# A change to a kernel

A Trainium2 kernel in raw Bass. Each change is traced through the code before it is run; then its result is given, and at the end why.

## The inputs

The reference program's inputs, by name, type and shape:

~~~text
x: float32 [50000, 128]
src: int32 [25000]
dst: int32 [25000]
edge_attr_128: float32 [25000, 128]
edge_weight: float32 [25000]
L0_gnn_lin_w: float32 [128, 128]
L0_gnn_att_src: float32 [1, 8, 16]
L0_gnn_att_dst: float32 [1, 8, 16]
L0_gnn_gat_bias: float32 [128]
L0_gnn_proj_w: float32 [128, 128]
L0_gnn_proj_b: float32 [128]
L0_gnn_ln_gamma: float32 [128]
L0_gnn_ln_beta: float32 [128]
L1_gnn_globals_g: float32 [1, 128]
L1_gnn_W_e_k: float32 [128, 128]
L1_gnn_W_e_b: float32 [128]
L1_gnn_eps: float32 [1, 1]
L1_gnn_W1: float32 [256, 512]
L1_gnn_b1: float32 [512]
L1_gnn_W2: float32 [512, 128]
L1_gnn_b2: float32 [128]
L2_gnn_factors: float32 [50000, 128]
L2_gnn_Wm: float32 [256, 128]
L2_gnn_bm: float32 [128]
L2_gnn_Wc: float32 [256, 128]
L2_gnn_bc: float32 [128]
L3_gnn_weight: float32 [128, 128]
L3_gnn_bias: float32 [1, 128]
L3_gnn_ln_gamma: float32 [128]
L3_gnn_ln_beta: float32 [128]
~~~

## The kernel

This version passes the check below. Parts that the changes do not touch are left out, as marked.

~~~python
import concourse.bass as bass
from concourse import mybir
from contextlib import ExitStack
F32, I32, BF16 = mybir.dt.float32, mybir.dt.int32, mybir.dt.bfloat16
ALU = mybir.AluOpType
ACT = mybir.ActivationFunctionType
P = 128
D = 128
N, E = 50000, 25000
HEADS, HD = 8, 16
HID = 512
SLOTS = 4
BLK = P * SLOTS
NBLK = 98
NPAD = NBLK * BLK
TILES = 196
EPAD = TILES * P
GROUPS = TILES // SLOTS
SROWS = EPAD + 16
REC = 4
PAD_ROWS = SROWS - EPAD
AW = D + 2 * HEADS
XW = D + 2
LO = 256
# ... lines 25 to 40 left out
def tables(nc):
# ... lines 42 to 62 left out
def prepare(nc, a, w):
    with ExitStack() as c:
        loaded, folded, vec, step = (c.enter_context(nc.semaphore(n)) for n in
                                     ("w_loaded", "w_folded", "w_vec", "w_step"))
        ps = c.enter_context(nc.psum_tensor("w_ps", [P, 4, 512], F32))
# ... lines 68 to 93 left out
        def _(dve):
# ... lines 95 to 97 left out
            for k in range(2):
                nc.vector.tensor_scalar(attm[:, k * HEADS:(k + 1) * HEADS], w["hmask"][:, :], att[:, k:k + 1], None,
                                        ALU.mult).then_inc(vec, 1)
# ... lines 101 to 132 left out
def done(eng, sem, g, before=0):
    eng.wait_ge(sem, g + (AHEAD + 1 - before))
def reused(eng, sem, value):
    if not (isinstance(value, int) and value == 0):
        eng.wait_ge(sem, value)
def pipelined(eng, stages, count, unroll):
    longest = max(lag for _, lag in stages)
    head = longest + unroll
    turns = (count - head) // unroll
    def step(tau, i):
        for stage, lag in stages:
            at = tau - lag
            if i is None:
                if 0 <= at < count:
                    stage(at, at // unroll, at % unroll)
            else:
                stage(i * unroll + at, i + at // unroll, at % unroll)
    for tau in range(head):
        step(tau, None)
    with eng.Fori(0, turns) as i:
        for u in range(unroll):
            step(head + u, i)
    for tau in range(head + turns * unroll, count + longest):
        step(tau, None)
class Phase:
# ... lines 158 to 160 left out
    def sb(self, name, shape, dt=F32):
        return self.ctx.enter_context(self.nc.sbuf_tensor(f"{self.name}_{name}", shape, dt))
    def ps(self, name, shape):
        return self.ctx.enter_context(self.nc.psum_tensor(f"{self.name}_{name}", shape, F32))
    def sem(self, name):
        self.all.append(self.ctx.enter_context(self.nc.semaphore(f"{self.name}_{name}")))
        return self.all[-1]
    def dma(self, w, n):
        first = sum(s in w["dma"] for s in self.all)
# ... lines 170 to 184 left out
        last = nc.tensor.transpose(out[:, j * P:(j + 1) * P], src[:, j, 0:D], ident[:, :])
# ... lines 186 to 188 left out
def stats4(ph, src, st):
    for j in range(SLOTS):
        last = ph.nc.vector.bn_stats(st[:, j, :], src[:, j, 0:D])
    return last
# ... lines 193 to 195 left out
        last = ph.nc.vector.bn_aggr(mv[:, j, :], st[:, j, :])
    return last
def normalise4(nc, out, src, scale, shift, func):
    for j in range(SLOTS):
        last = nc.scalar.activation(out[:, j, 0:D], src[:, j, 0:D], func, bias=shift(j), scale=scale(j))
    return last
def count_keys(nc, a, w, t, s):
    STEPS = TILES // SLOTS
    with ExitStack() as c:
        ph = Phase(nc, c, "H")
# ... lines 206 to 209 left out
        psC, psB = [ph.ps(f"psC{k}", [P, 2, LO]) for k in range(2)], ph.ps("psB", [P, 512])
# ... lines 211 to 235 left out
        def _(dve):
# ... lines 237 to 249 left out
            def hots(g, q, b):
                done(dve, s_cnt, g, 2)
                for k in range(2):
                    for j in range(SLOTS):
                        last = one_hots(nc, s, k, g * SLOTS + j, hi[:, b, k, j, :], lo[:, b, k, j, :])
                last.then_inc(s_hot, 1)
# ... lines 256 to 304 left out
        last = nc.tensor.matmul(table[:, half, :], hi[:, half * P:(half + 1) * P], lo, start=False, stop=True,
                                skip_group_check=True)
    return last
class Places:
    def __init__(self, ph, w, a, t, s, k, table, attributes=None):
        self.ph, self.nc, self.w, self.s, self.k, self.table = ph, ph.nc, w, s, k, table
# ... lines 311 to 316 left out
        self.before, self.earlier = ph.sb("before", [P, 4, PAIR]), ph.sb("earlier", [P, 4, PAIR])
        self.place, self.rec = ph.sb("place", [P, 4, PAIR], I32), ph.sb("prec", [P, 4, PAIR, table.shape[1]])
        self.psC, self.psL = ph.ps("psC", [P, 2, LO]), ph.ps("psL", [P, PAIR, 512])
        self.rows, self.scattered = ph.sems("rows", 4), ph.dma(w, 4)
        self.seeded, self.attached = ph.sem("seeded"), ph.sems("attached", 4)
        self.s_hot, self.s_copy, self.s_count, self.s_look, self.s_pick, self.s_place = ph.step(
            "hot", "copy", "count", "look", "pick", "place")
    def load(self, sp):
        def stage(g, q, m):
            done(sp, self.s_hot, g, 4)
            self.ph.apart(sp)
            for out, row in ((self.krow, self.row), (self.hrow, self.hi_row)):
                sp.dma_start(out[:, m], row[:, bass.ds(g * PAIR * P, PAIR * P)].to_broadcast([P, PAIR * P])).then_inc(self.rows[m], 16)
        return stage
    def attach(self, sp):
        def stage(g, q, m):
            reused(sp, self.scattered[m], q * 16 * PAIR)
            self.ph.apart(sp)
            sp.dma_start(self.rec[:, m, :, REC:], self.attributes[bass.ds(g * PAIR * P, PAIR * P), :].rearrange("(j p) d -> p j d", p=P)
                         ).then_inc(self.attached[m], 16)
        return stage
    def hots(self, dve):
        nc, s, k = self.nc, self.s, self.k
        def stage(g, q, m):
            b = m % 2
            dve.wait_ge(self.rows[m], q * 32 + 32)
            done(dve, self.s_hot, g, 1)
            done(dve, self.s_count, g * PAIR, 3)
            for j in range(PAIR):
                one_hots(nc, s, k, g * PAIR + j, self.hi[:, b, j, :], self.lo[:, b, j, :])
            done(dve, self.s_look, g * PAIR, 3)
            for half in range(2):
                nc.vector.tensor_scalar(self.hot_t[:, b, half, :], self.hrow[:, m], s["iotap"][:, half:half + 1], None, ALU.is_equal)
            done(dve, self.s_place, g, 2)
            for j in range(PAIR):
                last = nc.vector.scalar_tensor_tensor(self.scr[:, b, j, :], self.krow[:, m, j * P:(j + 1) * P],
                                                      s["key"][:, k, 0, bass.ds(g * PAIR + j, 1)], s["tri"][:, 0, :],
                                                      ALU.is_equal, ALU.mult, accum_out=self.before[:, m, j:j + 1])
            last.then_inc(self.s_hot, 1)
        return stage
    def picks(self, dve):
# ... lines 358 to 369 stand in the diff
            nc.vector.tensor_copy(self.rec[:, m, :, 0:REC], s["rec"][:, bass.ds(g * PAIR, PAIR), :]).then_inc(self.s_place, 1)
        return stage
    def copies(self, act, j):
        def stage(g, q, m):
            done(act, self.s_count, g * PAIR + j, 1)
            done(act, self.s_look, g * PAIR + j, 2)
            self.nc.scalar.activation(self.count[:, j], self.psC[:, :, :], ACT.Copy).then_inc(self.s_copy, 1)
# ... lines 377 to 382 left out
        def stage(g, q, m):
            b = m % 2
            done(pe, self.s_hot, g)
            done(pe, self.s_copy, g * PAIR + j)
            count_tile(nc, self.psC, self.hi[:, b, j, :], self.lo[:, b, j, :]).then_inc(self.s_count, 1)
            done(pe, self.s_pick, g * PAIR + j, 2)
            for half in range(2):
                last = nc.tensor.matmul(self.psL[:, j, 0:LO], self.hot_t[:, b, half, j * P:(j + 1) * P],
                                        self.count[:, j, half, :], start=(half == 0), stop=(half == 1))
            last.then_inc(self.s_look, 1)
        return stage
    def scatter(self, pool, limit):
        def stage(g, q, m):
            done(pool, self.s_place, g)
            if self.attributes is not None:
                pool.wait_ge(self.attached[m], q * 16 + 16)
            self.ph.apart(pool)
            for j in range(PAIR):
                self.nc.gpsimd.indirect_dma_start(self.table, bass.IndirectOffsetOnAxis(ap=self.place[:, m, j:j + 1], axis=0),
                                                  self.rec[:, m, j, :], None, bounds_check=limit,
                                                  oob_is_err=True).then_inc(self.scattered[m], 16)
        return stage
    def end(self, pool):
        for m in range(4):
            pool.wait_ge(self.scattered[m], 16 * PAIR * ((NBLK + 3 - m) // 4))
class Permute:
    def __init__(self, ph, w, order, field, table, out):
        self.ph, self.nc, self.order, self.field, self.table, self.out = ph, ph.nc, order, field, table, out
        self.recs, self.index = ph.sb("recs", [P, 4, PAIR, 4]), ph.sb("pindex", [P, 4, PAIR], I32)
        self.rows = ph.sb("prows", [P, 4, PAIR, D])
        self.listed, self.fetched, self.kept = ph.sems("listed", 4), ph.dma(w, 4), ph.sems("kept", 4)
        (self.s_index,) = ph.step("pindex")
    def load(self, sp):
        def stage(g, q, m):
            done(sp, self.s_index, g, 4)
            self.ph.apart(sp)
            sp.dma_start(self.recs[:, m], self.order[bass.ds(g * PAIR * P, PAIR * P), :].rearrange("(j p) f -> p j f", p=P)).then_inc(self.listed[m], 16)
        return stage
    def indices(self, dve):
        def stage(g, q, m):
            dve.wait_ge(self.listed[m], q * 16 + 16)
            reused(dve, self.fetched[m], q * 16 * PAIR)
            self.nc.vector.tensor_copy(self.index[:, m], self.recs[:, m, :, self.field]).then_inc(self.s_index, 1)
        return stage
    def gather(self, pool, limit):
        def stage(g, q, m):
            done(pool, self.s_index, g)
            reused(pool, self.kept[m], q * 16)
            self.ph.apart(pool)
            for j in range(PAIR):
                self.nc.gpsimd.indirect_dma_start(self.rows[:, m, j, :], None, self.table,
                                                  bass.IndirectOffsetOnAxis(ap=self.index[:, m, j:j + 1], axis=0),
                                                  bounds_check=limit, oob_is_err=True).then_inc(self.fetched[m], 16)
        return stage
    def store(self, sp):
        def stage(g, q, m):
            sp.wait_ge(self.fetched[m], (q + 1) * 16 * PAIR)
            self.ph.apart(sp)
            sp.dma_start(self.out[bass.ds(g * PAIR * P, PAIR * P), :].rearrange("(j p) d -> p j d", p=P), self.rows[:, m]).then_inc(self.kept[m], 16)
        return stage
    def end(self, sp, pool=None):
        for m in range(4):
            sp.wait_ge(self.kept[m], 16 * ((NBLK + 3 - m) // 4))
    def end_pool(self, pool):
        for m in range(4):
            pool.wait_ge(self.fetched[m], 16 * PAIR * ((NBLK + 3 - m) // 4))
def attention_inputs(nc, a, w, t, s):
    with ExitStack() as c:
        ph = Phase(nc, c, "A")
        x, st, mv, sd = ph.sb("x", [P, 4, SLOTS, D]), ph.sb("st", [P, 2, SLOTS, 6]), ph.sb("mv", [P, 2, SLOTS, 2]), ph.sb("sd", [P, 2, SLOTS])
        rs, nm = ph.sb("rs", [P, 2, SLOTS]), ph.sb("nm", [P, 2, SLOTS])
# ... lines 454 to 456 left out
        s_raw, s_stat, s_sd, s_rs, s_h, s_tr, s_hT, s_mm, s_o = ph.step("raw", "stat", "sd", "rs", "h", "tr", "hT", "mm", "o")
        ch2 = ph.sem("ch")
        pl = Places(ph, w, a, t, s, 1, t["by_dst"], a["edge_attr"])
        block = new_block(nc, c, ph.all)
        @block.sync
        def _(sp):
            ph.start(sp)
            def load(g, q, m):
                done(sp, s_h, g, 4)
                sp.dma_start(x[:, m], blocks4(a["x"], g * BLK)).then_inc(loaded[m], 16)
            def store(g, q, m):
# ... lines 468 to 471 left out
            pipelined(sp, [(load, 0), (pl.load(sp), 0), (pl.attach(sp), 2), (store, 4)], NBLK, 4)
            for m in range(4):
                sp.wait_ge(stored[m], 32 * ((NBLK + 3 - m) // 4))
        @block.gpsimd
        def _(pool):
            limit = pool.to_reg(SROWS - 1)
            pipelined(pool, [(pl.scatter(pool, limit), 4)], NBLK, 4)
            pl.end(pool)
        @block.vector
        def _(dve):
            c2 = Tally(dve, ch2, 1)
            def stats(g, q, m):
# ... lines 484 to 486 left out
                stats4(ph, x[:, m], st[:, b]).then_inc(s_raw, 1)
            def aggregate(g, q, m):
                b = m % 2
                done(dve, s_raw, g)
                done(dve, s_rs, g, 2)
                done(dve, s_sd, g, 2)
                aggregate4(ph, dve, st[:, b], mv[:, b]).then_inc(s_stat, 1)
            def scale(g, q, m):
                b = m % 2
                done(dve, s_sd, g)
                done(dve, s_h, g, 2)
                c2.begin(g)
                c2.inc(nc.vector.reciprocal(rs[:, b, :], sd[:, b, :]))
# ... lines 500 to 506 stand in the diff
                b = m % 2
                done(act, s_stat, g)
                done(act, s_rs, g, 2)
                nc.scalar.activation(sd[:, b, :], mv[:, b, :, 1], ACT.Sqrt, bias=w["eps"][:, :]).then_inc(s_sd, 1)
            def relu(g, q, m):
# ... lines 512 to 514 left out
                normalise4(nc, h[:, b], x[:, m], lambda j: rs[:, b, j:j + 1], lambda j: nm[:, b, j:j + 1], ACT.Relu).then_inc(s_h, 1)
            def evacuate(g, q, m):
# ... lines 517 to 520 left out
            def output(g, q, m):
                b = m % 2
                done(act, s_mm, g)
                reused(act, stored[m], q * 32)
                nc.scalar.activation(o[:, m], psO[:, b, :, 0:AW], ACT.Copy).then_inc(s_o, 1)
            act.wait_ge(pl.seeded, 1)
            pipelined(act, [(pl.copies(act, 0), 2), (evacuate, 2), (pl.copies(act, 1), 2), (output, 3), (relu, 1), (deviation, 0)], NBLK, 4)
        @block.tensor
        def _(pe):
            def turn(g, q, m):
                b = m % 2
                done(pe, s_h, g)
# ... lines 533 to 543 left out
def attention_outputs(nc, a, w, t, s):
    with ExitStack() as c:
        ph = Phase(nc, c, "B")
        x, ga, xb = ph.sb("x", [P, 4, SLOTS, D]), ph.sb("ga", [P, 4, SLOTS, D]), ph.sb("xb", [P, 2, SLOTS, D])
        gT, y, yg, xo = ph.sb("gT", [P, 2, BLK]), ph.sb("y", [P, 2, SLOTS, D]), ph.sb("yg", [P, 2, SLOTS, D]), ph.sb("xo", [P, 4, SLOTS, XW])
        st, mv, sd = ph.sb("st", [P, 2, 2, SLOTS, 6]), ph.sb("mv", [P, 2, 2, SLOTS, 2]), ph.sb("sd", [P, 2, 2, SLOTS])
        rs, nm = ph.sb("rs", [P, 2, SLOTS]), ph.sb("nm", [P, 2, SLOTS])
        psT, psO = ph.ps("psT", [P, BLK]), ph.ps("psO", [P, 4, SLOTS, D])
        loaded, loaded_x, stored = ph.sems("loaded", 4), ph.sems("loaded_x", 4), ph.sems("stored", 4)
        s_xb, s_tr, s_gT, s_mm, s_st1, s_sd1, s_rs1, s_y, s_yg, s_st2, s_sd2, s_xo, s_raw1, s_x1, s_raw2 = ph.step(
            "xb", "tr", "gT", "mm", "st1", "sd1", "rs1", "y", "yg", "st2", "sd2", "xo", "raw1", "x1", "raw2")
        ch2, ch4 = ph.sems("ch", 2)
        pl = Places(ph, w, a, t, s, 0, t["by_src"])
        block = new_block(nc, c, ph.all)
        @block.sync
        def _(sp):
            ph.start(sp)
            def load(g, q, m):
                done(sp, s_tr, g, 4)
                sp.dma_start(ga[:, m], blocks4(t["gat"], g * BLK)).then_inc(loaded[m], 16)
            def load_x(g, q, m):
                done(sp, s_xb, g, 4)
                sp.dma_start(x[:, m], blocks4(a["x"], g * BLK)).then_inc(loaded_x[m], 16)
            def store(g, q, m):
                b = m % 2
                done(sp, s_xo, g)
                sp.dma_start(blocks4(t["x1"], g * BLK), xo[:, m]).then_inc(stored[m], 16)
            pipelined(sp, [(load, 0), (pl.load(sp), 0), (load_x, 4), (store, 9)], NBLK, 4)
            for m in range(4):
                sp.wait_ge(stored[m], 16 * ((NBLK + 3 - m) // 4))
        @block.gpsimd
        def _(pool):
            def shift(g, q, m):
# ... lines 577 to 580 left out
            def gain(g, q, m):
# ... lines 582 to 584 left out
                nc.gpsimd.tensor_tensor(yg[:, b], y[:, b], w["g0"][:, :].unsqueeze(1).to_broadcast([P, SLOTS, D]), ALU.mult).then_inc(s_yg, 1)
# ... lines 586 to 589 left out
        def _(dve):
            c2, c4 = Tally(dve, ch2, 1), Tally(dve, ch4, 1)
            def first(g, q, m):
# ... lines 593 to 595 left out
                stats4(ph, psO[:, m], st[:, 0, b]).then_inc(s_raw1, 1)
            def aggregate1(g, q, m):
# ... lines 598 to 601 left out
                aggregate4(ph, dve, st[:, 0, b], mv[:, 0, b]).then_inc(s_st1, 1)
            def scale(g, q, m):
                b = m % 2
                done(dve, s_sd1, g)
                done(dve, s_y, g, 2)
                c2.begin(g)
                c2.inc(nc.vector.reciprocal(rs[:, b, :], sd[:, 0, b, :]))
                c2.wait()
                nc.vector.scalar_tensor_tensor(nm[:, b, :], mv[:, 0, b, :, 0], -1.0, rs[:, b, :], ALU.mult, ALU.mult).then_inc(s_rs1, 1)
                c2.end()
            def second(g, q, m):
# ... lines 613 to 616 left out
                reused(dve, stored[m], q * 16)
                nc.vector.tensor_tensor(xo[:, m, :, 0:D], yg[:, b], xb[:, b], ALU.add).then_inc(s_x1, 1)
            def stats2(g, q, m):
# ... lines 620 to 622 left out
                stats4(ph, xo[:, m], st[:, 1, b]).then_inc(s_raw2, 1)
            def aggregate2(g, q, m):
# ... lines 625 to 628 left out
                aggregate4(ph, dve, st[:, 1, b], mv[:, 1, b]).then_inc(s_st2, 1)
            def finish(g, q, m):
                b = m % 2
                done(dve, s_sd2, g)
                c4.begin(g)
                c4.inc(nc.vector.reciprocal(xo[:, m, :, D:D + 1], sd[:, 1, b, :].unsqueeze(2)))
# ... lines 635 to 641 stand in the diff
                b = m % 2
                done(act, s_tr, g)
                done(act, s_mm, g, 2)
                nc.scalar.activation(gT[:, b], psT[:, :], ACT.Copy).then_inc(s_gT, 1)
# ... lines 646 to 649 left out
            def normalise(g, q, m):
# ... lines 651 to 653 left out
                normalise4(nc, y[:, b], psO[:, m], lambda j: rs[:, b, j:j + 1], lambda j: nm[:, b, j:j + 1], ACT.Identity).then_inc(s_y, 1)
# ... lines 655 to 658 left out
            act.wait_ge(pl.seeded, 1)
            pipelined(act, [(pl.copies(act, 0), 2), (evacuate, 1), (deviation2, 8), (normalise, 5), (pl.copies(act, 1), 2), (deviation1, 4)], NBLK, 4)
        @block.tensor
        def _(pe):
            def turn(g, q, m):
# ... lines 664 to 667 left out
            def project(g, q, m):
# ... lines 669 to 671 left out
                done(pe, s_y, g, 4)
# ... lines 673 to 678 left out
def mlp(nc, a, w, t):
    with ExitStack() as c:
        ph = Phase(nc, c, "C")
        x, ag, xb = ph.sb("x", [P, 4, SLOTS, XW]), ph.sb("ag", [P, 4, SLOTS, D]), ph.sb("xb", [P, 2, SLOTS, D])
        h, hh, hT, r, xo = ph.sb("h", [P, 2, SLOTS, D]), ph.sb("hh", [P, 2, SLOTS, D]), ph.sb("hT", [P, 2, BLK]), ph.sb("r", [P, 2, 4, BLK]), ph.sb("xo", [P, 4, SLOTS, XW])
        st, mv, sd = ph.sb("st", [P, 2, SLOTS, 6]), ph.sb("mv", [P, 2, SLOTS, 2]), ph.sb("sd", [P, 2, SLOTS])
        psT, psH, psO = ph.ps("psT", [P, 2, BLK]), ph.ps("psH", [P, 4, BLK]), ph.ps("psO", [P, 2, BLK])
        loaded, stored = ph.sems("loaded", 4), ph.sems("stored", 4)
        s_xb, s_h, s_hh, s_tr, s_hT, s_up, s_ra, s_rv, s_mm, s_st, s_sd, s_xo, s_x2, s_raw = ph.step(
# ... lines 688 to 693 left out
        def _(sp):
            ph.start(sp)
            def load(g, q, m):
# ... lines 697 to 701 left out
            def store(g, q, m):
                b = m % 2
                done(sp, s_xo, g)
                sp.dma_start(blocks4(t["x2"], g * BLK), xo[:, m]).then_inc(stored[m], 16)
            pipelined(sp, [(load, 0), (pm.load(sp), 0), (pm.store(sp), 4), (store, 6)], NBLK, 4)
            pm.end(sp)
            for m in range(4):
                sp.wait_ge(stored[m], 16 * ((NBLK + 3 - m) // 4))
        @block.gpsimd
        def _(pool):
            def shift(g, q, m):
# ... lines 713 to 720 left out
        def _(dve):
            c2 = Tally(dve, ch2, 1)
            def combine(g, q, m):
# ... lines 724 to 726 left out
                nc.vector.scalar_tensor_tensor(hh[:, b], h[:, b], w["eps1"][:, :], ag[:, m], ALU.mult, ALU.add).then_inc(s_hh, 1)
            def evacuate(g, q, m):
# ... lines 729 to 739 left out
            def add(g, q, m):
# ... lines 741 to 745 left out
                nc.vector.tensor_tensor(xo[:, m, :, 0:D], psO[:, b].rearrange("p (j d) -> p j d", j=SLOTS), xb[:, b], ALU.add).then_inc(s_x2, 1)
            def stats(g, q, m):
                b = m % 2
                done(dve, s_x2, g)
                stats4(ph, xo[:, m], st[:, b]).then_inc(s_raw, 1)
            def aggregate(g, q, m):
                b = m % 2
                done(dve, s_raw, g)
                aggregate4(ph, dve, st[:, b], mv[:, b]).then_inc(s_st, 1)
            def finish(g, q, m):
# ... lines 756 to 760 left out
                nc.vector.scalar_tensor_tensor(xo[:, m, :, D + 1:XW], mv[:, b, :, 0:1], -1.0, xo[:, m, :, D:D + 1], ALU.mult, ALU.mult).then_inc(s_xo, 1)
# ... lines 762 to 764 left out
        def _(act):
            def node(g, q, m):
# ... lines 767 to 769 left out
                normalise4(nc, h[:, b], x[:, m], lambda j: x[:, m, j, D:D + 1], lambda j: x[:, m, j, D + 1:XW], ACT.Relu).then_inc(s_h, 1)
# ... lines 771 to 784 left out
        def _(pe):
            def turn(g, q, m):
# ... lines 787 to 812 left out
def factor_update(nc, a, w, t):
    with ExitStack() as c:
        ph = Phase(nc, c, "D")
        x, ag, xh = ph.sb("x", [P, 4, SLOTS, XW]), ph.sb("ag", [P, 4, SLOTS, D]), ph.sb("xh", [P, 4, SLOTS, D])
        h, hT, aT, xo = ph.sb("h", [P, 2, SLOTS, D]), ph.sb("hT", [P, 2, BLK]), ph.sb("aT", [P, 2, BLK]), ph.sb("xo", [P, 4, SLOTS, XW])
        st, mv, sd = ph.sb("st", [P, 2, SLOTS, 6]), ph.sb("mv", [P, 2, SLOTS, 2]), ph.sb("sd", [P, 2, SLOTS])
        psT, psA, psO = ph.ps("psT", [P, 2, BLK]), ph.ps("psA", [P, 2, BLK]), ph.ps("psO", [P, 2, SLOTS, D])
        loaded, stored = ph.sems("loaded", 4), ph.sems("stored", 4)
        s_h, s_xh, s_ta, s_th, s_aT, s_hT, s_mm, s_st, s_sd, s_xo, s_x3, s_raw = ph.step("h", "xh", "ta", "th", "aT", "hT", "mm", "st", "sd", "xo", "x3", "raw")
# ... lines 822 to 824 left out
        def _(sp):
            ph.start(sp)
            def load(g, q, m):
# ... lines 828 to 831 left out
            def store(g, q, m):
                b = m % 2
                done(sp, s_xo, g)
                sp.dma_start(blocks4(t["x3"], g * BLK), xo[:, m]).then_inc(stored[m], 16)
            pipelined(sp, [(load, 0), (store, 7)], NBLK, 4)
            for m in range(4):
                sp.wait_ge(stored[m], 16 * ((NBLK + 3 - m) // 4))
# ... lines 839 to 847 left out
        def _(dve):
            c2 = Tally(dve, ch2, 1)
            def evacuate(g, q, m):
# ... lines 851 to 854 left out
            def add(g, q, m):
# ... lines 856 to 860 left out
                nc.vector.scalar_tensor_tensor(xo[:, m, :, 0:D], psO[:, b], 0.0, xh[:, m], ALU.max, ALU.add).then_inc(s_x3, 1)
            def stats(g, q, m):
                b = m % 2
                done(dve, s_x3, g)
                stats4(ph, xo[:, m], st[:, b]).then_inc(s_raw, 1)
            def aggregate(g, q, m):
# ... lines 867 to 869 left out
                aggregate4(ph, dve, st[:, b], mv[:, b]).then_inc(s_st, 1)
            def finish(g, q, m):
# ... lines 872 to 876 left out
                nc.vector.scalar_tensor_tensor(xo[:, m, :, D + 1:XW], mv[:, b, :, 0:1], -1.0, xo[:, m, :, D:D + 1], ALU.mult, ALU.mult).then_inc(s_xo, 1)
# ... lines 878 to 880 left out
        def _(act):
            def node(g, q, m):
# ... lines 883 to 886 left out
                normalise4(nc, h[:, b], x[:, m], lambda j: x[:, m, j, D:D + 1], lambda j: x[:, m, j, D + 1:XW], ACT.Relu).then_inc(s_h, 1)
            def evacuate(g, q, m):
# ... lines 889 to 897 left out
            pipelined(act, [(evacuate, 2), (deviation, 5), (node, 0)], NBLK, 4)
        @block.tensor
        def _(pe):
# ... lines 901 to 905 left out
            def turn(g, q, m):
                b = m % 2
                done(pe, s_h, g)
# ... lines 909 to 920 left out
            pipelined(pe, [(combine, 3), (turn, 1), (turn_sums, 0)], NBLK, 4)
def graph_output(nc, a, w, t, out):
    with ExitStack() as c:
# ... lines 924 to 930 stand in the diff
        loaded, loaded_x, stored = ph.sems("loaded", 4), ph.sems("loaded_x", 4), ph.sems("stored", 4)
        s_xb, s_tr, s_aT, s_mm, s_zm, s_e, s_st, s_ve, s_rs, s_nm, s_y, s_xo, s_u, s_raw, s_yg = ph.step(
            "xb", "tr", "aT", "mm", "zm", "e", "st", "ve", "rs", "nm", "y", "xo", "u", "raw", "yg")
# ... lines 934 to 936 left out
        def _(sp):
            ph.start(sp)
            def load(g, q, m):
                done(sp, s_tr, g, 4)
                sp.dma_start(ag[:, m], blocks4(t["sum_src"], g * BLK)).then_inc(loaded[m], 16)
            def load_x(g, q, m):
                done(sp, s_xb, g, 4)
                sp.dma_start(x[:, m], blocks4(t["x3"], g * BLK)[:, :, 0:D]).then_inc(loaded_x[m], 16)
            def store(g, q, m):
# ... lines 946 to 952 stand in the diff
        def _(pool):
            nc.gpsimd.memset(half[:, :], -0.5).then_inc(s_half, 1)
            pool.wait_ge(s_half, 1)
            def shift(g, q, m):
# ... lines 957 to 960 left out
            def power(g, q, m):
# ... lines 962 to 964 left out
                ph.apart(pool)
                nc.gpsimd.tensor_scalar(ve[:, b, :], mv[:, b, :, 1], LN_EPS, None, ALU.add).then_inc(s_ve, 1)
                done(pool, s_ve, g)
# ... lines 968 to 974 stand in the diff
                b = m % 2
                done(dve, s_mm, g)
                done(dve, s_e, g, 2)
                nc.vector.tensor_scalar(zm[:, b], psO[:, b], 0.0, None, ALU.min).then_inc(s_zm, 1)
# ... lines 979 to 995 stand in the diff
                done(dve, s_rs, g)
                nc.vector.scalar_tensor_tensor(nm[:, b, :], mv[:, b, :, 0], -1.0, rs[:, b, :], ALU.mult, ALU.mult).then_inc(s_nm, 1)
            def gain(g, q, m):
                b = m % 2
                done(dve, s_y, g)
                nc.vector.tensor_tensor(y[:, b], y[:, b], w["g3"][:, :].unsqueeze(1).to_broadcast([P, SLOTS, D]), ALU.mult).then_inc(s_yg, 1)
            def add(g, q, m):
                b = m % 2
                done(dve, s_yg, g)
# ... lines 1005 to 1011 stand in the diff
                b = m % 2
                done(act, s_tr, g)
                done(act, s_mm, g, 2)
                nc.scalar.activation(aT[:, b], psT[:, b], ACT.Copy).then_inc(s_aT, 1)
            def exponential(g, q, m):
# ... lines 1017 to 1019 left out
                nc.scalar.activation(rz[:, b], psO[:, b], ACT.Relu)
                nc.scalar.activation(e[:, b], zm[:, b], ACT.Exp).then_inc(s_e, 1)
            def normalise(g, q, m):
# ... lines 1023 to 1030 stand in the diff
                b = m % 2
                pe.wait_ge(loaded[m], q * 16 + 16)
                done(pe, s_aT, g, 2)
                transposes4(nc, psT[:, b], ag[:, m], w["ident"]).then_inc(s_tr, 1)
# ... lines 1035 to 1043 left out
            pipelined(pe, [(turn, 0), (project, 1)], NBLK, 4)
class Edges(Phase):
    def __init__(self, nc, ctx, w, name, table, key, first, second, widths):
        super().__init__(nc, ctx, name)
        self.table, self.key, self.fields = table, key, (first, second)
        self.rec, self.nxt = self.sb("rec", [P, 4, SLOTS, 4]), self.sb("nxt", [P, 4, SLOTS])
        self.index, self.goal = self.sb("index", [P, 4, 2, SLOTS], I32), self.sb("goal", [P, 4, SLOTS], I32)
# ... lines 1051 to 1057 stand in the diff
        self.s_idx, self.s_goal, self.s_k, self.s_kr, self.s_flag, self.s_msg, self.s_scan, self.s_back, self.s_rows = self.step(
            "idx", "goal", "k", "kr", "flag", "msg", "scan", "back", "rows")
    def load(self, sp, users):
        def stage(g, q, m):
            for s in users:
                done(sp, s, g, 4)
            sp.dma_start(self.rec[:, m], self.table[bass.ds(g * BLK, BLK), 0:REC].rearrange("(j p) f -> p j f", p=P)).then_inc(self.loaded[m], 16)
            sp.dma_start(self.nxt[:, m], self.table[bass.ds(g * BLK + 1, BLK), self.key:self.key + 1].rearrange("(j p) f -> p (j f)", p=P),
                         allow_slow_non_contiguous=True).then_inc(self.loaded[m], 16)
        return stage
    def indices(self, dve):
        def stage(g, q, m):
            dve.wait_ge(self.loaded[m], q * 32 + 32)
            reused(dve, self.gathered[m], q * 16 * SLOTS * sum(f is not None for f in self.fields))
            for k, field in enumerate(self.fields):
                if field is not None:
                    last = self.nc.vector.tensor_copy(self.index[:, m, k], self.rec[:, m, :, field])
            last.then_inc(self.s_idx, 1)
        return stage
    def goals(self, dve):
        nc, tally = self.nc, Tally(dve, self.own, 1)
        def stage(g, q, m):
            reused(dve, self.scattered[m], q * 16 * SLOTS)
            tally.begin(g)
            tally.inc(nc.vector.tensor_tensor(self.same[:, m], self.nxt[:, m], self.rec[:, m, :, self.key], ALU.is_equal))
            tally.wait()
            nc.vector.scalar_tensor_tensor(self.goal[:, m], self.same[:, m], SKIP, self.rec[:, m, :, self.key],
                                           ALU.mult, ALU.add).then_inc(self.s_goal, 1)
            tally.end()
        return stage
    def flags(self, dve, user):
        def stage(g, q, m):
            b = m % 2
            done(dve, self.s_kr, g)
            done(dve, user, g, 2)
            self.nc.vector.tensor_tensor(self.flag[:, b], self.kr[:, b, 1:BLK + 1], self.kr[:, b, 0:BLK], ALU.is_equal).then_inc(self.s_flag, 1)
        return stage
    def clear(self, dve):
        self.nc.vector.memset(self.kr[:, 1, BLK:BLK + 1], -1.0)
        self.nc.vector.memset(self.sums[:, 1, BLK - 1:BLK], 0.0).then_inc(self.init, 1)
        dve.wait_ge(self.init, 1)
    def evacuate(self, dve):
# ... lines 1100 to 1109 stand in the diff
        def gather(g, q, m):
            done(pool, self.s_idx, g)
            for s in users:
                done(pool, s, g, 4)
            self.apart(pool)
            for k, x in enumerate(tables):
                for j in range(SLOTS):
                    nc.gpsimd.indirect_dma_start(self.got[k][:, m, j, :], None, x,
                                                 bass.IndirectOffsetOnAxis(ap=self.index[:, m, k, j:j + 1], axis=0),
                                                 bounds_check=limits[k], oob_is_err=True).then_inc(self.gathered[m], 16)
        def scatter(g, q, m):
            done(pool, self.s_rows, g)
            done(pool, self.s_goal, g)
# ... lines 1123 to 1131 stand in the diff
    def arrived(self, eng, q, m, tables):
        eng.wait_ge(self.gathered[m], (q + 1) * 16 * SLOTS * tables)
    def key_rows(self, pe):
        def stage(g, q, m):
            pe.wait_ge(self.loaded[m], q * 32 + 32)
            done(pe, self.s_kr, g, 1)
            for j in range(SLOTS):
                last = self.nc.tensor.transpose(self.psK[:, j * P:(j + 1) * P],
                                                self.rec[:, m, j, self.key:self.key + 1].to_broadcast([P, P]), self.ident[:, :])
            last.then_inc(self.s_k, 1)
        return stage
    def back(self, pe):
        def stage(g, q, m):
            done(pe, self.s_scan, g)
            done(pe, self.s_rows, g, 1)
            for j in range(SLOTS):
                last = self.nc.tensor.transpose(self.psB[:, j * P:(j + 1) * P], self.sums[:, m % 2, j * P:(j + 1) * P], self.ident[:, :])
            last.then_inc(self.s_back, 1)
        return stage
    def key_copy(self, act):
        def stage(g, q, m):
            b = m % 2
            done(act, self.s_k, g)
            done(act, self.s_kr, g, 1)
            done(act, self.s_flag, g, 2)
            act.wait_ge(self.init, 1)
            self.nc.scalar.activation(self.kr[:, b, 0:1], self.kr[:, 1 - b, BLK:BLK + 1], ACT.Copy)
            self.nc.scalar.activation(self.kr[:, b, 1:BLK + 1], self.psK[:, :], ACT.Copy).then_inc(self.s_kr, 1)
        return stage
def message_edges(nc, a, w, t, layer):
    with ExitStack() as c:
        if layer == 1:
            ph = Edges(nc, c, w, "F1", t["by_dst"], 1, 0, None, [XW, D])
            tables, ordered, target = [t["x1"]], t["by_dst"], t["sum_dst"]
        elif layer == 2:
            ph = Edges(nc, c, w, "F2", t["by_src"], 0, 0, None, [XW, D])
            tables, ordered, target = [t["x2"]], t["factors"], t["sum_src"]
        else:
            ph = Edges(nc, c, w, "F3", t["by_src"], 0, 1, None, [XW])
            tables, ordered, target = [t["x3"]], None, t["sum_src"]
        ph.ident = w["ident"]
        first = REC if layer == 1 else 0
# ... lines 1174 to 1178 left out
        s_h, s_hw, s_te, s_bT, s_th, s_hT, s_z, s_zb, s_zc, s_ex = ph.step("h", "hw", "te", "bT", "th", "hT", "z", "zb", "zc", "ex")
# ... lines 1180 to 1182 left out
        def _(sp):
            ph.start(sp)
            def second(g, q, m):
                done(sp, s_te, g, 4)
                ph.apart(sp)
                sp.dma_start(ph.got[1][:, m], ordered[bass.ds(g * BLK, BLK), first:].rearrange("(j p) d -> p j d", p=P)).then_inc(fetched[m], 16)
            stages = [(ph.load(sp, [ph.s_idx, ph.s_goal, ph.s_k] + ([s_hw] if layer == 3 else [])), 0)]
# ... lines 1190 to 1196 stand in the diff
            c1 = Tally(dve, ch, 4)
            def operand(g, q, m):
                done(dve, s_te, g)
                done(dve, s_z, g, 2)
                nc.vector.tensor_copy(bT[:, m % 2], psE[:, :]).then_inc(s_bT, 1)
            def weigh(g, q, m):
                done(dve, s_h, g)
                nc.vector.tensor_tensor(h[:, m % 2], h[:, m % 2], ph.rec[:, m, :, 3:4].to_broadcast([P, SLOTS, D]), ALU.mult).then_inc(s_hw, 1)
            def clip(g, q, m):
# ... lines 1206 to 1208 left out
            def mish(g, q, m):
# ... lines 1210 to 1213 left out
                c1.inc(nc.vector.scalar_tensor_tensor(num[:, b], ex[:, b], 2.0, ex[:, b], ALU.add, ALU.mult))
                c1.wait()
                c1.inc(nc.vector.tensor_scalar(den[:, b], num[:, b], 2.0, None, ALU.add))
                c1.inc(nc.vector.tensor_tensor(num[:, b], num[:, b], zb[:, b], ALU.mult))
# ... lines 1218 to 1220 left out
                nc.vector.tensor_tensor(msg[:, b], num[:, b], den[:, b], ALU.mult).then_inc(ph.s_msg, 1)
                c1.end()
            def scan(g, q, m):
                b = m % 2
                done(dve, ph.s_msg if layer < 3 else s_z, g)
                done(dve, ph.s_flag, g)
                done(dve, ph.s_scan, g, 1)
                done(dve, ph.s_back, g, 2)
                nc.vector.tensor_tensor_scan(ph.sums[:, b], ph.flag[:, b], msg[:, b] if layer < 3 else psZ[:, b],
# ... lines 1230 to 1236 stand in the diff
                stages = [(index, 0), (weigh, 2), (scan, 4), (evacuate, 5), (flags, 3), (goal, 3)]
            pipelined(dve, stages, GROUPS, 4)
        @block.scalar
        def _(act):
            def node(g, q, m):
# ... lines 1242 to 1244 left out
                done(act, {1: s_z, 2: s_th, 3: s_z}[layer], g, 2)
                normalise4(nc, h[:, b], x, lambda j: x[:, j, D:D + 1], lambda j: x[:, j, D + 1:XW], ACT.Relu).then_inc(s_h, 1)
            def argument(g, q, m):
# ... lines 1248 to 1250 left out
                nc.scalar.activation(zb[:, b], psZ[:, b], ACT.Identity, bias=w["bee"][:, :]).then_inc(s_zb, 1)
            def exponential(g, q, m):
# ... lines 1253 to 1256 left out
            def evacuate(g, q, m):
# ... lines 1258 to 1268 left out
            keys = ph.key_copy(act)
            if layer == 1:
                stages = [(operand, 2), (exponential, 4), (argument, 3), (keys, 3), (node, 1)]
            elif layer == 2:
                stages = [(evacuate, 2), (keys, 3), (message, 3), (node, 1)]
            else:
                stages = [(keys, 3), (node, 1)]
            pipelined(act, stages, GROUPS, 4)
        @block.tensor
        def _(pe):
            def turn(g, q, m):
# ... lines 1280 to 1282 left out
            def turn_node(g, q, m):
                done(pe, s_h, g)
                done(pe, s_hT, g, 1)
                transposes4(nc, psH[:, :], h[:, m % 2], w["ident"]).then_inc(s_th, 1)
            def product1(g, q, m):
                b = m % 2
                done(pe, s_bT, g)
                done(pe, s_h, g)
# ... lines 1291 to 1302 left out
                nc.tensor.matmul(psZ[:, b], w["wm"][:, 1, :], bT[:, b], start=False, stop=True).then_inc(s_z, 1)
            def turn_weighed(g, q, m):
                done(pe, s_hw, g)
                done(pe, ph.s_scan, g, 2)
# ... lines 1307 to 1313 stand in the diff
                stages = [(back, 5), (turn_weighed, 3), (keys, 2)]
            pipelined(pe, stages, GROUPS, 4)
def attention_edges(nc, a, w, t):
    with ExitStack() as c:
        ph = Edges(nc, c, w, "F0", t["by_dst"], 1, 0, 1, [AW, AW])
        ph.ident = w["ident"]
# ... lines 1320 to 1324 left out
        dn, rd, t1, t2 = ph.sb("dn", [P, 2, SLOTS, HEADS]), ph.sb("rd", [P, 2, SLOTS, HEADS]), ph.sb("t1", [P, 4, SLOTS, D]), ph.sb("t2", [P, 2, SLOTS, D])
# ... lines 1326 to 1330 left out
        def heads(x):
            return x.unsqueeze(3).to_broadcast([P, SLOTS, HEADS, HD])
        def split(x):
            return x.rearrange("p j (h f) -> p j h f", h=HEADS)
        @block.sync
        def _(sp):
            ph.start(sp)
            pipelined(sp, [(ph.load(sp, [ph.s_idx, ph.s_goal, ph.s_k]), 0)], GROUPS, 4)
        @block.gpsimd
        def _(pool):
            ph.run_pool(pool, [t["att"], t["att"]], t["gat"], [s_ph])
        @block.vector
        def _(dve):
# ... lines 1344 to 1388 left out
            def weighed(g, q, m):
# ... lines 1390 to 1392 left out
                done(dve, ph.s_rows, g, 4)
                nc.vector.tensor_tensor(split(t1[:, m]), split(ph.got[1][:, m, :, 0:D]), heads(p_[:, m, 1]), ALU.mult)
                nc.vector.tensor_tensor(split(phs[:, b]), split(ph.got[0][:, m, :, 0:D]), heads(p_[:, m, 0]), ALU.mult).then_inc(s_ph, 1)
            def scan(g, q, m):
# ... lines 1397 to 1401 left out
                nc.vector.tensor_tensor_scan(dsum[:, b], r[:, m], psP[0:HEADS, :], dsum[:, 1 - b, BLK - 1:BLK], ALU.mult, ALU.add)
                nc.vector.tensor_tensor_scan(ph.sums[:, b], rS[:, b], psM[:, :], ph.sums[:, 1 - b, BLK - 1:BLK],
                                             ALU.mult, ALU.add).then_inc(ph.s_scan, 1)
            def finish(g, q, m):
# ... lines 1406 to 1419 stand in the diff
        @block.scalar
        def _(act):
            def decay(g, q, m):
# ... lines 1423 to 1426 left out
            def weights(g, q, m):
                b = m % 2
                done(act, s_lm, g)
                done(act, ph.s_rows, g, 4)
# ... lines 1431 to 1435 left out
            pipelined(act, [(ph.key_copy(act), 2), (weights, 3), (decay, 3), (spread, 4)], GROUPS, 4)
        @block.tensor
        def _(pe):
# ... lines 1439 to 1463 left out
            def back(g, q, m):
# ... lines 1465 to 1471 left out
def program(nc, a, out):
    t = tables(nc)
    with ExitStack() as c:
        def sb(name, shape):
            return c.enter_context(nc.sbuf_tensor("k_" + name, shape, F32))
# ... lines 1477 to 1484 left out
        w["dma"] = [c.enter_context(nc.semaphore(f"pool_dma{k}")) for k in range(8)]
# ... lines 1486 to 1499 left out
def kernel(**inputs):
# ... lines 1501 to 1504 left out
    def rows(x, count, fill=0):
# ... lines 1506 to 1542 left out
~~~

## The check

Each version is built for the chip and then run in the instruction-level simulator with its race detector on. The run must end, and the outputs must be finite and agree with the reference within bounds. A version can fail by a data race, a semaphore race, a deadlock, NaN or inf, wrong values, a read of memory that it has not written, or a refusal by the build. The simulator fills memory that was never written with NaN and refuses most reads of bytes that still belong to an earlier tile.

## Change 1, to the kernel above

~~~diff
--- before.py
+++ after.py
@@ -358,12 +358,16 @@
         nc, s, k = self.nc, self.s, self.k
         def stage(g, q, m):
             b = m % 2
-            done(dve, self.s_place, g, 1)
+            done(dve, self.s_place, g, 2)
             for j in range(PAIR):
                 done(dve, self.s_look, g * PAIR + j)
                 nc.vector.scalar_tensor_tensor(self.scr2[:, b, j, :], s["iota"][:, :], s["key"][:, k, 2, bass.ds(g * PAIR + j, 1)],
                                                self.psL[:, j, 0:LO], ALU.is_equal, ALU.mult,
                                                accum_out=self.earlier[:, m, j:j + 1]).then_inc(self.s_pick, 1)
+        return stage
+    def places(self, dve):
+        nc, s = self.nc, self.s
+        def stage(g, q, m):
             done(dve, self.s_pick, g * PAIR + PAIR - 1)
             reused(dve, self.scattered[m], q * 16 * PAIR)
             nc.vector.tensor_tensor(self.place[:, m], self.before[:, m], self.earlier[:, m], ALU.add)
@@ -500,7 +504,7 @@
                 c2.wait()
                 nc.vector.scalar_tensor_tensor(nm[:, b, :], mv[:, b, :, 0], -1.0, rs[:, b, :], ALU.mult, ALU.mult).then_inc(s_rs, 1)
                 c2.end()
-            pipelined(dve, [(pl.picks(dve), 3), (scale, 1), (stats, 0), (pl.hots(dve), 1), (aggregate, 0)], NBLK, 4)
+            pipelined(dve, [(pl.picks(dve), 3), (scale, 1), (pl.places(dve), 3), (stats, 0), (pl.hots(dve), 1), (aggregate, 0)], NBLK, 4)
         @block.scalar
         def _(act):
             def deviation(g, q, m):
@@ -635,7 +639,7 @@
                 c4.wait()
                 nc.vector.scalar_tensor_tensor(xo[:, m, :, D + 1:XW], mv[:, 1, b, :, 0:1], -1.0, xo[:, m, :, D:D + 1], ALU.mult, ALU.mult).then_inc(s_xo, 1)
                 c4.end()
-            pipelined(dve, [(scale, 5), (pl.picks(dve), 3), (second, 7), (finish, 8), (pl.hots(dve), 1), (stats2, 7), (first, 3), (aggregate2, 7), (aggregate1, 3)], NBLK, 4)
+            pipelined(dve, [(scale, 5), (pl.picks(dve), 3), (second, 7), (pl.places(dve), 3), (finish, 8), (pl.hots(dve), 1), (stats2, 7), (first, 3), (aggregate2, 7), (aggregate1, 3)], NBLK, 4)
         @block.scalar
         def _(act):
             def evacuate(g, q, m):
@@ -924,7 +928,7 @@
         ph = Phase(nc, c, "E")
         x, ag, xb = ph.sb("x", [P, 4, SLOTS, D]), ph.sb("ag", [P, 4, SLOTS, D]), ph.sb("xb", [P, 2, SLOTS, D])
         aT, zm, e, rz = ph.sb("aT", [P, 2, BLK]), ph.sb("zm", [P, 2, SLOTS, D]), ph.sb("e", [P, 2, SLOTS, D]), ph.sb("rz", [P, 2, SLOTS, D])
-        u, y, xo = ph.sb("u", [P, 2, SLOTS, D]), ph.sb("y", [P, 2, SLOTS, D]), ph.sb("xo", [P, 4, SLOTS, D])
+        u, y, xo = ph.sb("u", [P, 4, SLOTS, D]), ph.sb("y", [P, 2, SLOTS, D]), ph.sb("xo", [P, 4, SLOTS, D])
         st, mv, ve = ph.sb("st", [P, 2, SLOTS, 6]), ph.sb("mv", [P, 2, SLOTS, 2]), ph.sb("ve", [P, 2, SLOTS])
         rs, nm, half = ph.sb("rs", [P, 2, SLOTS]), ph.sb("nm", [P, 2, SLOTS]), ph.sb("half", [P, SLOTS])
         psT, psO = ph.ps("psT", [P, 2, BLK]), ph.ps("psO", [P, 2, SLOTS, D])
@@ -946,7 +950,7 @@
                 b = m % 2
                 done(sp, s_xo, g)
                 sp.dma_start(blocks4(out, g * BLK), xo[:, m]).then_inc(stored[m], 16)
-            pipelined(sp, [(load, 0), (load_x, 3), (store, 7)], NBLK, 4)
+            pipelined(sp, [(load, 0), (load_x, 4), (store, 8)], NBLK, 4)
             for m in range(4):
                 sp.wait_ge(stored[m], 16 * ((NBLK + 3 - m) // 4))
         @block.gpsimd
@@ -968,7 +972,7 @@
                 done(pool, s_nm, g, 2)
                 done(pool, s_y, g, 2)
                 nc.gpsimd.tensor_tensor(rs[:, b, :], ve[:, b, :], half[:, :], ALU.pow).then_inc(s_rs, 1)
-            pipelined(pool, [(shift, 5), (power, 4)], NBLK, 4)
+            pipelined(pool, [(shift, 6), (power, 5)], NBLK, 4)
         @block.vector
         def _(dve):
             def clip(g, q, m):
@@ -979,17 +983,17 @@
             def elu(g, q, m):
                 b = m % 2
                 done(dve, s_e, g)
-                done(dve, s_y, g, 2)
-                done(dve, s_nm, g, 2)
-                nc.vector.scalar_tensor_tensor(u[:, b], e[:, b], -1.0, rz[:, b], ALU.add, ALU.add).then_inc(s_u, 1)
+                done(dve, s_y, g, 4)
+                nc.vector.scalar_tensor_tensor(u[:, m], e[:, b], -1.0, rz[:, b], ALU.add, ALU.add).then_inc(s_u, 1)
             def stats(g, q, m):
                 b = m % 2
                 done(dve, s_u, g)
                 done(dve, s_st, g, 2)
-                stats4(ph, u[:, b], st[:, b]).then_inc(s_raw, 1)
+                stats4(ph, u[:, m], st[:, b]).then_inc(s_raw, 1)
             def aggregate(g, q, m):
                 b = m % 2
                 done(dve, s_raw, g)
+                done(dve, s_nm, g, 2)
                 aggregate4(ph, dve, st[:, b], mv[:, b]).then_inc(s_st, 1)
             def scale(g, q, m):
                 b = m % 2
@@ -1005,7 +1009,7 @@
                 done(dve, s_xb, g)
                 reused(dve, stored[m], q * 16)
                 nc.vector.tensor_tensor(xo[:, m], y[:, b], xb[:, b], ALU.add).then_inc(s_xo, 1)
-            pipelined(dve, [(scale, 5), (gain, 6), (elu, 4), (add, 6), (stats, 4), (clip, 2), (aggregate, 4)], NBLK, 4)
+            pipelined(dve, [(scale, 6), (gain, 7), (elu, 4), (add, 7), (stats, 4), (clip, 2), (aggregate, 4)], NBLK, 4)
         @block.scalar
         def _(act):
             def evacuate(g, q, m):
@@ -1023,8 +1027,8 @@
                 b = m % 2
                 done(act, s_nm, g)
                 done(act, s_xo, g, 2)
-                normalise4(nc, y[:, b], u[:, b], lambda j: rs[:, b, j:j + 1], lambda j: nm[:, b, j:j + 1], ACT.Identity).then_inc(s_y, 1)
-            pipelined(act, [(evacuate, 1), (exponential, 3), (normalise, 5)], NBLK, 4)
+                normalise4(nc, y[:, b], u[:, m], lambda j: rs[:, b, j:j + 1], lambda j: nm[:, b, j:j + 1], ACT.Identity).then_inc(s_y, 1)
+            pipelined(act, [(evacuate, 1), (exponential, 3), (normalise, 6)], NBLK, 4)
         @block.tensor
         def _(pe):
             def turn(g, q, m):
@@ -1051,7 +1055,7 @@
         self.same = self.sb("same", [P, 4, SLOTS])
         self.got = [self.sb(f"got{k}", [P, 4, SLOTS, n]) for k, n in enumerate(widths)]
         self.kr, self.flag = self.sb("kr", [P, 2, BLK + 1]), self.sb("flag", [P, 2, BLK])
-        self.sums, self.rows = self.sb("sums", [P, 2, BLK]), self.sb("rows", [P, 2, SLOTS, D])
+        self.sums, self.rows = self.sb("sums", [P, 2, BLK]), self.sb("rows", [P, 4, SLOTS, D])
         self.psK, self.psB = self.ps("psK", [P, BLK]), self.ps("psB", [P, BLK])
         self.loaded, self.gathered, self.scattered = self.sems("loaded", 4), self.dma(w, 4), self.dma(w, 4)
         self.own, self.init = self.sem("own"), self.sem("init")
@@ -1100,10 +1104,10 @@
         def stage(g, q, m):
             b = m % 2
             done(dve, self.s_back, g)
-            reused(dve, self.scattered[(m + 2) % 4], (q + m // 2) * 16 * SLOTS)
-            self.nc.vector.tensor_copy(self.rows[:, b], self.psB[:, :].rearrange("p (j d) -> p j d", j=SLOTS)).then_inc(self.s_rows, 1)
-        return stage
-    def run_pool(self, pool, tables, target, users):
+            reused(dve, self.scattered[m], q * 16 * SLOTS)
+            self.nc.vector.tensor_copy(self.rows[:, m], self.psB[:, :].rearrange("p (j d) -> p j d", j=SLOTS)).then_inc(self.s_rows, 1)
+        return stage
+    def run_pool(self, pool, tables, target, users, lag=6):
         nc = self.nc
         limits = [pool.to_reg(x.shape[0] - 1) for x in tables]
         last = pool.to_reg(NPAD - 1)
@@ -1123,9 +1127,9 @@
             self.apart(pool)
             for j in range(SLOTS):
                 nc.gpsimd.indirect_dma_start(target, bass.IndirectOffsetOnAxis(ap=self.goal[:, m, j:j + 1], axis=0),
-                                             self.rows[:, m % 2, j, :], None, bounds_check=last, oob_is_err=False
+                                             self.rows[:, m, j, :], None, bounds_check=last, oob_is_err=False
                                              ).then_inc(self.scattered[m], 16)
-        pipelined(pool, [(gather, 0), (scatter, 6)], GROUPS, 4)
+        pipelined(pool, [(gather, 0), (scatter, lag)], GROUPS, 4)
         for m in range(4):
             pool.wait_ge(self.gathered[m], 16 * SLOTS * len(tables) * ((GROUPS + 3 - m) // 4))
             pool.wait_ge(self.scattered[m], 16 * SLOTS * ((GROUPS + 3 - m) // 4))
@@ -1190,7 +1194,7 @@
             pipelined(sp, stages + ([(second, 0)] if layer < 3 else []), GROUPS, 4)
         @block.gpsimd
         def _(pool):
-            ph.run_pool(pool, tables, target, [s_h])
+            ph.run_pool(pool, tables, target, [s_h], 7 if layer == 1 else 6)
         @block.vector
         def _(dve):
             ph.clear(dve)
@@ -1230,7 +1234,7 @@
                                              ph.sums[:, 1 - b, BLK - 1:BLK], ALU.mult, ALU.add).then_inc(ph.s_scan, 1)
             index, goal, flags, evacuate = ph.indices(dve), ph.goals(dve), ph.flags(dve, ph.s_scan), ph.evacuate(dve)
             if layer == 1:
-                stages = [(index, 0), (clip, 3), (evacuate, 5), (flags, 3), (goal, 3), (mish, 4), (scan, 4)]
+                stages = [(index, 0), (evacuate, 6), (clip, 3), (flags, 3), (goal, 4), (mish, 4), (scan, 4)]
             elif layer == 2:
                 stages = [(index, 0), (operand, 2), (scan, 4), (evacuate, 5), (flags, 3), (goal, 3)]
             else:
@@ -1307,7 +1311,7 @@
                 transposes4(nc, psZ[:, m % 2], h[:, m % 2], w["ident"]).then_inc(s_z, 1)
             keys, back = ph.key_rows(pe), ph.back(pe)
             if layer == 1:
-                stages = [(back, 5), (product1, 2), (keys, 2), (turn, 1)]
+                stages = [(product1, 2), (keys, 2), (turn, 1), (back, 5)]
             elif layer == 2:
                 stages = [(back, 5), (product2, 3), (turn_node, 2), (keys, 2), (turn, 1)]
             else:
@@ -1406,14 +1410,14 @@
                 b = m % 2
                 done(dve, ph.s_back, g)
                 done(dve, ph.s_rows, g, 1)
-                reused(dve, ph.scattered[(m + 2) % 4], (q + m // 2) * 16 * SLOTS)
+                reused(dve, ph.scattered[m], q * 16 * SLOTS)
                 c3.begin(g)
                 nc.vector.tensor_tensor(dn[:, b], psD[:, :, :], p_[:, m, 1], ALU.add)
                 c3.inc(nc.vector.tensor_tensor(t2[:, b], t1[:, m], ph.psB[:, :].rearrange("p (j d) -> p j d", j=SLOTS), ALU.add))
                 c3.wait()
                 c3.inc(nc.vector.reciprocal(rd[:, b], dn[:, b]))
                 c3.wait()
-                nc.vector.tensor_tensor(split(ph.rows[:, b]), split(t2[:, b]), heads(rd[:, b]), ALU.mult).then_inc(ph.s_rows, 1)
+                nc.vector.tensor_tensor(split(ph.rows[:, m]), split(t2[:, b]), heads(rd[:, b]), ALU.mult).then_inc(ph.s_rows, 1)
                 c3.end()
             pipelined(dve, [(ph.indices(dve), 0), (exponents, 3), (finish, 5), (logits, 1), (ph.flags(dve, s_d), 2), (maximum, 2), (weighed, 3),
                             (ph.goals(dve), 3), (scan, 4)], GROUPS, 4)
~~~

### Trace

1. The diff, hunk by hunk.
   - `Places.picks` waits `s_place` with before=2 instead of 1. Its tail (`place`, `rec`, `s_place`) becomes `places`.
   - Phase A and phase B DVE lists gain `(pl.places(dve), 3)`.
   - Phase E: `u` goes from 2 to 4 slots. SP becomes load_x 4, store 8; pool becomes shift 6, power 5.
   - Phase E DVE: `elu` and `stats` use `u[:, m]`, `elu` waits `s_y` before=4, and the `s_nm` wait moves to `aggregate`. Lags become scale 6, gain 7, add 7. ACT `normalise` reads `u[:, m]` at lag 6.
   - Edges: `rows` has 4 slots. `evacuate`, `scatter` and F0's `finish` index it by m and wait `scattered[m]`. `run_pool` takes a lag, 7 for layer 1.
   - Layer 1 DVE list: evacuate 5→6 and moved, goal 3→4. Layer 1 PE list: `back` moves to the end.

2. Meaning of the waits. `done(eng, sem, g, before)` is `wait_ge(sem, g + (AHEAD + 1 - before))`. The seeding lines are left out. Uses such as `done(pool, self.s_goal, g)` before the scatter that reads `goal` need exactly g+1 stage increments, so the seed is AHEAD. Therefore before=4 at g=4 asks for AHEAD+1, which is the increment of trip 0.

3. Do `scr2` and `earlier` stay protected in `picks`? `scr2[:, b]` was last written by trip g-2. `s_place` of g-2 follows `done(dve, self.s_pick, g * PAIR + PAIR - 1)` for g-2, so both picks of that trip are complete. `earlier[:, m]` was last read by `places` of g-4, which is older still. At g=6 the wait needs place 4, issued one turn before. This closes.

4. Does `places` have its inputs and names? It binds `nc, s` and uses `m`, `g`, `q`. It waits the last pick of g. `before[:, m]` comes from `hots` g, which PE's look g waited for through `s_hot`. `place` and `rec` wait `scattered[m]` at q*32. `hots` at turn tau handles tau-1 and waits place tau-3; `places` handles tau-3 earlier in the same list. In A, `scale` now sits between picks and places; it needs `sd` of tau-1, which ACT issues in its turn tau-1. In B, `second` handles tau-7, far older than place tau-3; the pool list there is left out. Nothing printed breaks.

5. Phase E storage. `u[:, m]` at g=4 overwrites trip 0, whose last reader is `normalise`; `done(dve, s_y, g, 4)` waits for it. `stats` of trip 0 precedes that normalise through st, rs and nm. `mv[:, b]` of g-2 is read by `power` and `scale`; `done(dve, s_nm, g, 2)` in `aggregate` follows both, since scale waits `s_rs`. The removed `s_nm` wait in elu is thus replaced where `mv` is written.

6. Phase E order at tau=12. DVE scale(6) needs `s_rs` 6, from pool turn 11, which needs `s_st` 6 from DVE turn 10. elu(8) needs `s_y` 4, from ACT turn 10. aggregate(8) needs `s_nm` 6, issued at the head of this turn. gain(5) needs `s_y` 5, from ACT turn 11. load_x(8) needs `s_xb` 4, from pool turn 10. At the end, store(97) is at tau=105, and `count + longest` is 106. No cycle is printed.

7. Rows in Edges. At g=4, m=0, q=1, `evacuate` waits `scattered[0]` ≥ 64, the four scatters of trip 0, before writing `rows[:, 0]`. `scatter` reads the same slot after `s_rows` and `s_goal`. Last group, g=48: m=0, q=12, threshold 768, the twelve earlier uses. In F0, `finish` has the same threshold, and goals stay at lag 3. The buffer change is sound.

8. Can the layer 1 scatter lag of 7 block? evacuate(tau-6) waits scatter tau-10, issued at pool turn tau-3. goal(tau-4) waits scatter tau-8, issued at pool turn tau-1. On PE, back(tau-5) at the end of the turn needs scan tau-5, from DVE turn tau-1. Those waits point backwards.

9. Who else waits on `s_goal`, now that goal runs one turn later? SP in message_edges runs `ph.load(sp, [ph.s_idx, ph.s_goal, ph.s_k] + ...)` at lag 0. Its stage does `for s in users: done(sp, s, g, 4)` before the loads of `rec` and `nxt`. So load(g) needs goal(g-4). DVE's first stage is `(index, 0)`, whose body begins `dve.wait_ge(self.loaded[m], q * 32 + 32)`, so index(g) needs load(g).

10. Layer 1 by hand. Turns 0 to 3: index(0..3) run after load(0..3), whose `s_goal` thresholds AHEAD-3 to AHEAD are met by the seed. goal has lag 4, so `0 <= at` fails and no goal is issued. Turn 4: m=0, q=1, index(4) waits `loaded[0]` ≥ 64. Only load(0) has incremented it, to 32. load(4) waits `s_goal` ≥ 4+AHEAD+1-4 = AHEAD+1. The only increment that reaches it is goal(0), which stands in DVE's turn 4 behind index(4) and evacuate.

11. Is there a way around that? Each engine has its own instruction stream, and the Trainium skill's PSUM page calls the VectorE queue strict FIFO, so goal(0) cannot pass index(4). SP cannot reach load(4)'s DMAs past its own wait. With lag 3, goal(0) was issued in turn 3, so load(4) was free. Layers 2 and 3 and F0 still have goal at 3 and do not form this cycle.

12. Weighing. The slot changes and the waits of phase E close, and Places shows no fault in the printed lines. The layer 1 cycle index(4) → load(4) → goal(0) → index(4) depends on no timing and occurs on every schedule, with `loaded[0]` at 32 and `s_goal` at AHEAD. Nothing traced before it fails. The forecast is a hang in phase F1.

Verdict before the run: it deadlocks (chance of passing: 3 in 100).

### Result

The version deadlocked.

~~~text
DeadlockException: Deadlock detected!
simulate(): machine quiescent with 13 timeline(s) still parked — deadlock:
  Core 0: DVE waits for SP, SP waits for DVE.
  The program has branches, so an instruction said to be still to come may never run.
  Core 0: DVE is stuck at I-8286 (EventSemaphore, just before kernel.py:1078): F1_loaded0 (Sem232) is 32 and must be >= 64. SP I-7872 (DMACopy, kernel.py:1068) would add 16, but comes 2 instructions after I-7863, where SP is stuck; 3 more instructions would add to it.
  Core 0: SP is stuck at I-7863 (EventSemaphore, just before kernel.py:1068): F1_goal (Sem239) is 4 and must be >= 5. DVE I-8296 (TensorScalarPtr, kernel.py:1088) would add 1, but comes 7 instructions after I-8286, where DVE is stuck; 16 more instructions would add to it.
  Core 0: PE is stuck at I-9263 (Matmult, kernel.py:1143): F1_kr (Sem241) is 6 and must be >= 7. ACT I-8943 (Activation, kernel.py:1163) would add 1, but comes 7 instructions after I-8933, where ACT is stuck; 10 more instructions would add to it.
  Core 0: PL is stuck at I-8019 (EventSemaphore, just before kernel.py:1121): F1_idx (Sem238) is 8 and must be >= 9. DVE I-8287 (TensorCopy, kernel.py:1078) would add 1, but come
~~~

## Trying a fix

Step 10 found it: `F1_loaded0` is 32 of 64 before `index(4)`; `F1_goal` is 4 of 5 before `load(4)`. The cut PE and PL entries follow. `goal(0)` must precede `index(4)`; reordering supplies this and keeps lag 4. Other layers have lag 3.

~~~diff
--- before.py
+++ after.py
@@ -1235,5 +1235,5 @@
             index, goal, flags, evacuate = ph.indices(dve), ph.goals(dve), ph.flags(dve, ph.s_scan), ph.evacuate(dve)
             if layer == 1:
-                stages = [(index, 0), (evacuate, 6), (clip, 3), (flags, 3), (goal, 4), (mish, 4), (scan, 4)]
+                stages = [(goal, 4), (index, 0), (evacuate, 6), (clip, 3), (flags, 3), (mish, 4), (scan, 4)]
             elif layer == 2:
                 stages = [(index, 0), (operand, 2), (scan, 4), (evacuate, 5), (flags, 3), (goal, 3)]
~~~

In turn tau, `goal(tau-4)` waits only for scatter tau-8, of pool turn tau-1; its records arrived before `index(tau-4)`. It frees `load(tau)`, then `index(tau)` proceeds. No count or space total changes. The remaining risk is a later fault that the hang hid, in the rest of F1 or in phase E, which rests partly on left-out lines; the printed waits there point backwards. Chance of passing: 86 in 100.

The patched version passed the check.

The run confirms that placing `(goal, 4)` before `(index, 0)` breaks the cycle; it was not run on a chip. This cures the fault and keeps lag 4. From turn 4 on, load(tau) starts only after goal(tau-4), so `index(tau)`, next in that turn, waits out the load. Lag 3 in change 1's list order would break this cycle too, untested here; ahead of `(index, 0)` it would not do, because goal(tau-3) would wait for scatter tau-7, which Pool issues after a gather that needs `index(tau)`. "waits only for scatter tau-8" omits the `tally.wait()` inside goal. Of the PE and PL entries only PL's is cut, and that the PE wait "follow[s]" rests on ACT's unprinted wait.

## Why change 1 failed

The rule comes from the code: a slot reused after four trips must be freed by a stage that its engine issues before the lag 0 consumer of the reload. The passing kernel had the same waits in `load`, `indices` and `goals`, but goal at lag 3 stood one turn ahead of that consumer. The Trainium skill calls the VectorE queue strict FIFO, and the streams meet only through semaphores, so a chip would hang as well (not run).

The trace in hindsight. The trace's forecast was right, and steps 9 to 11 decided it. Step 3 is false in "place 4, issued one turn before": places(4) has turn 7 and picks(6) turn 9, two turns. Step 10 is false in "behind index(4) and evacuate": at lag 6 evacuate issues nothing in turn 4; clip(1) and flags(1) stand between. Step 1 is false in saying that `scatter` waits `scattered[m]`: it waits `s_rows` and `s_goal` and increments `scattered[m]`. Step 2 inferred the seed from the printed uses, since the seeding lines are left out; the message's goal value of 4 before any goal ran, one below the AHEAD+1 that `load(4)` asks for, confirms it. Step 4 rested partly on the left-out Pool list of phase B, and step 6 on the left-out body of phase E's `shift`. The patched version keeps the four-slot `rows` and the scatter lag of 7, so for the simulator steps 7 and 8 stand.

To carry over. When a stage's lag in a software pipeline grows, check every load that waits on its semaphore: with four slots and a lag 0 consumer in the same engine's turn, the freeing stage must stay at lag 3 or less, or at lag 4 stand before that consumer.
